# A change to a kernel

A Trainium2 kernel in Tile. Each change is traced through the code before it is run; then its result is given, and at the end why.

## The inputs

From the reference program:

~~~python
kernel_name = 'mk_recurrent_d1_jaxref_r2_63b9a3'
_drawn_inputs = setup_inputs
def setup_inputs(seed: int=0):
    np.random.seed(seed)
    _w = jnp.asarray
    def _L0_attn_setup():
        import jax, jax.numpy as jnp
        import numpy as np
        import math
        B, L, D, N = (8, 2048, 512, 16)
        key = jax.random.key(seed)
        k1, k2, k3, k4, k5, k6 = jax.random.split(key, 6)
        return {'x': jax.random.normal(k1, (B, L, D), dtype=jnp.float32), 'delta': jax.random.normal(k2, (D, N, 1), dtype=jnp.float32), 'alpha': jax.random.normal(k3, (D, N, 1), dtype=jnp.float32), 'beta': jax.random.normal(k4, (D, N, 1), dtype=jnp.float32), 'gamma': jax.random.normal(k5, (D, N), dtype=jnp.float32), 'omega': jax.random.normal(k6, (D,), dtype=jnp.float32)}
    _L0_attn_in = _L0_attn_setup()
    def _L0_ffn_setup():
        import jax, jax.numpy as jnp
        import numpy as np
        D_MODEL = 512
        NUM_EXPERTS = 8
        TOP_K = 2
        key = jax.random.key(seed)
        ks = jax.random.split(key, 5)
        scale = 1.0 / np.sqrt(D_MODEL)
        x = jax.random.normal(ks[0], (4, 1024, D_MODEL), dtype=jnp.float32)
        We = jax.random.uniform(ks[1], (NUM_EXPERTS, D_MODEL, D_MODEL), jnp.float32, -scale, scale)
        be = jax.random.uniform(ks[2], (NUM_EXPERTS, D_MODEL), jnp.float32, -scale, scale)
        Wg = jax.random.uniform(ks[3], (NUM_EXPERTS, D_MODEL), jnp.float32, -scale, scale)
        bg = jax.random.uniform(ks[4], (NUM_EXPERTS,), jnp.float32, -scale, scale)
        return {'x': x, 'We': We, 'be': be, 'Wg': Wg, 'bg': bg}
    _L0_ffn_in = _L0_ffn_setup()
    _d = {'L0_attn_x': _L0_attn_in['x'], 'L0_attn_delta': _L0_attn_in['delta'], 'L0_attn_alpha': _L0_attn_in['alpha'], 'L0_attn_beta': _L0_attn_in['beta'], 'L0_attn_gamma': _L0_attn_in['gamma'], 'L0_attn_omega': _L0_attn_in['omega'], 'L0_ffn_We': _L0_ffn_in['We'], 'L0_ffn_be': _L0_ffn_in['be'], 'L0_ffn_Wg': _L0_ffn_in['Wg'], 'L0_ffn_bg': _L0_ffn_in['bg']}
    _x0 = _d['L0_attn_x']
    _d['L0_attn_x'] = jax.random.normal(jax.random.fold_in(jax.random.key(seed), 1), (2, 4096, 512), dtype=_x0.dtype)
    del _x0
    return _d
def setup_inputs(seed=0):
    import zlib
    import numpy as np
    out = dict(_drawn_inputs(seed))
    spreads = {}
    factors = {'L0_ffn_be': 4.592}
    for name, (base, spread) in spreads.items():
        noise = np.random.default_rng([zlib.crc32(name.encode()), seed]).standard_normal(out[name].shape)
        drawn = base * np.exp(spread * noise) if base else spread * noise
        out[name] = jnp.asarray(drawn.astype(out[name].dtype))
    for name, factor in factors.items():
        out[name] = (out[name] * factor).astype(out[name].dtype)
    return out
~~~

## The kernel

This version passes the check below. Parts that the changes do not touch are left out, as marked.

~~~python
from contextlib import ExitStack
import concourse.bass as bass
import concourse.tile as tile
from concourse import mybir
from concourse.masks import make_identity
from concourse._compat import with_exitstack
FP = mybir.dt.float32
BF = mybir.dt.bfloat16
U32 = mybir.dt.uint32
I32 = mybir.dt.int32
AF = mybir.ActivationFunctionType
ALU = mybir.AluOpType
AX = mybir.AxisListType
P = 128
EPS = 1e-5
SX = 4
AHEAD = 6
NOWHERE = float(1 << 20)
class InOrder:
    def __init__(self, tc):
        self.tc = tc
        self.last = {}
        self.info = mybir.DependencyInfo(
            mybir.DependencyClass.NoSync, mybir.DependencyReason.SCHED_ONLY
# ... lines 25 to 27 left out
    def follow(self, made):
        before = self.last.get(made.ins.engine)
        if before is not None:
            self.tc.add_manual_dep(made.ins, before.name, self.info, reason="in order")
        self.last[made.ins.engine] = made.ins
        return made
class InOrderEngine:
    def __init__(self, order, engine):
        self.order = order
        self.engine = engine
    def __getattr__(self, name):
        make = getattr(self.engine, name)
        return lambda *args, **kwargs: self.order.follow(make(*args, **kwargs))
@with_exitstack
def tile_ssm_then_moe(
    ctx: ExitStack,
    tc: tile.TileContext,
    x: bass.AP,
    x_rev: bass.AP,
    params: bass.AP,
    omega: bass.AP,
    w_e: bass.AP,
    b_e: bass.AP,
    w_g: bass.AP,
    b_g: bass.AP,
    out: bass.AP,
    n_batch: int,
):
    nc = tc.nc
    C, _, D = x_rev.shape
    T = C * P
    NE = w_e.shape[0]
    KD = D // P
    N = params.shape[2] * P // D
    GD = P // N
    G = D // GD
    CB = C // n_batch
    NT = C + NE - 1
    QD = D // 4
    GQ = QD // GD
    NR = 4
    NP = GD // NR
    NS = 4
    TB = 4
    PSUM = bass.MemoryType.PSUM
    const = ctx.enter_context(tc.tile_pool(name="const", bufs=1))
# ... lines 74 to 97 stand in the diff
        q_chunk = abc.tile([P, G], FP)
        coef_p = abc.tile([P, G, NP], FP)
        stats = abc.tile([P, C, 4], FP)
# ... lines 101 to 266 stand in the diff
        ohs = [rtile("oh0", None, BF), rtile("oh1", None, BF)]
        tmp = rtile("tmp")
# ... lines 269 to 305 stand in the diff
            tot = ps_r.tile([P, C, NE], FP, tag="rt", name=f"tot{r}")
            io.tensor.matmul(
                tot.rearrange("p c e -> p (c e)"), ones, ohs[r].rearrange("p c e -> p (c e)"),
                start=True, stop=True,
            )
            io.vector.tensor_copy(by_e, tot.rearrange("p c e -> p e c"))
            io.vector.tensor_tensor_scan(
                upto.rearrange("p e c -> p (e c)"), mask.rearrange("p e c -> p (e c)"),
                by_e.rearrange("p e c -> p (e c)"), 0.0, ALU.mult, ALU.add,
            )
            n_t, ends, starts, one = (te[:, i, :] for i in range(4))
            io.vector.tensor_scalar(te_i, upto[:, :, C - 1], float(P - 1), None, ALU.add)
            io.vector.tensor_scalar(te_i, te_i, 7, None, ALU.arith_shift_right)
            io.vector.tensor_copy(n_t, te_i)
            io.vector.memset(one, 1.0)
# ... lines 321 to 332 stand in the diff
            pre = ps_r.tile([P, C, NE], FP, tag="rt", name=f"pre{r}")
            io.tensor.matmul(
                pre.rearrange("p c e -> p (c e)"), tri, ohs[r].rearrange("p c e -> p (c e)"),
                start=True, stop=True,
            )
# ... lines 338 to 394 stand in the diff
                io.tensor.transpose(pw[:, i, :], powers[:, i, 0:P], ident)
            w = work.tile([P, NS, P], FP, tag="w", bufs=1)
            io.vector.tensor_copy(w, pw)
            return w
        def states(u, w, decay):
            gs = slice(u * NS, (u + 1) * NS)
            ph = ps_w.tile([P, NS, NP, C], FP, tag="hw")
            for i in range(NS):
                g = u * NS + i
                for r in range(NR):
                    at = g % GQ * GD + r * NP
                    io.tensor.matmul(
                        ph[32 * r : 32 * r + 32, i, :, :], w[:, i, 32 * r : 32 * r + 32],
# ... lines 408 to 436 stand in the diff
                    ch = r * NP + d
                    for h in range(2):
                        half = slice(h * P // 2, (h + 1) * P // 2)
# ... lines 440 to 451 stand in the diff
            io.tensor.matmul(
                ps.rearrange("p c v -> p (c v)"), flip, stats.rearrange("p c v -> p (c v)"),
                start=True, stop=True,
            )
            sf = tmp.rearrange("p c e -> p (c e)")[:, 0 : 4 * C].rearrange("p (c v) -> p c v", v=4)
            io.vector.tensor_copy(sf, ps)
            io.sync.dma_start(
                out=s_dram[:, D : D + 4].rearrange("(c p) v -> p c v", p=P), in_=sf
            )
        w_all = big[:, 1:3, :].rearrange("p i (e k d) -> p (i e) k d", k=KD, d=D)
        def load_expert(e, half):
            ks = slice(half * KD // 2, (half + 1) * KD // 2)
            io.sync.dma_start(
# ... lines 465 to 470 stand in the diff
                out=s_dram[:, D * qi // 4 : D * (qi + 1) // 4].rearrange(
                    "(c p) d -> p c d", p=P
# ... lines 473 to 519 stand in the diff
            out=big[:, 4, 0 : NE * D].rearrange("p (e d) -> p e d", d=D),
            in_=b_e.to_broadcast([P, NE, D]),
        )
        for part in range(NC):
            store(3, part)
    with ExitStack() as cc:
        mp = cc.enter_context(tc.tile_pool(name="more", bufs=1))
        ps_t = cc.enter_context(tc.tile_pool(name="ps_t2", bufs=2, space=PSUM))
        ps_e = cc.enter_context(tc.tile_pool(name="ps_e", bufs=4, space=PSUM))
        w_sb = big[:, 1:3, :].rearrange("p i (e k d) -> p (i e) k d", k=KD, d=D)
        be_sb = big[:, 4, 0 : NE * D].rearrange("p (e d) -> p e d", d=D)
        spare = {4: NE * D, 3: 0, 0: 0}
        def buffers(n, region, width):
            at = spare[region]
            spare[region] = at + n * width
            assert spare[region] <= QD * C
            return [big[:, region, at + i * width : at + (i + 1) * width] for i in range(n)]
        FIRST = AHEAD + 1
        def more(n, width, name):
            return [mp.tile([P, width], FP, name=f"{name}{i}") for i in range(n)]
        xn_b = buffers(2, 4, D) + more(1, D, "xn")
        xnT_b = buffers(2, 4, D) + more(2, D, "xnT")
        yx_b = buffers(2, 4, 2 * D) + buffers(5, 3, 2 * D) + more(4, 2 * D, "yx")
        sg_b = buffers(4, 3, D + SX) + more(6, D + SX, "sg")
# ... lines 544 to 547 left out
        def gather(to, of, idx):
            io.gpsimd.indirect_dma_start(
                out=to, out_offset=None, in_=of,
                in_offset=bass.IndirectOffsetOnAxis(ap=idx, axis=0),
            )
        puts = []
        def scatter(to, r, j, of):
            put = io.gpsimd.indirect_dma_start(
                out=to, out_offset=bass.IndirectOffsetOnAxis(ap=o_idx[r][:, j : j + 1], axis=0),
                in_=of, in_offset=None, bounds_check=T - 1, oob_is_err=False,
            )
            for before in puts:
                tc.declare_no_dep(
                    put.ins, before.ins, reason="each token has one slot: other rows"
                )
            puts.append(put)
        held_e = {}
        def experts_of(r, j, engine):
            n = 4
            key = (r, j // n, engine)
            if key not in held_e:
                j0 = j // n * n
                j1 = min(j0 + n, NT)
                _, held_e[key] = nc.values_load_multi_w_load_instructions(
                    e_idx[r][0:1, j0:j1], engines=[engine], min_val=0, max_val=NE - 1,
                    skip_runtime_bounds_check_because="a count of NE - 1 comparisons",
                )
            return held_e[key][j % n]
        work_list = [(r, j) for r in range(2) for j in range(NT)]
# ... lines 577 to 581 left out
        def fetch(i):
            r, j = work_list[i]
            if r == 0 or j < FIRST:
                gather(x_of(i), x, x_idx[r][:, j : j + 1])
            if r == 1:
                gather(sg_b[j % len(sg_b)], s_dram[:, :], x_idx[r][:, j : j + 1])
        def fetch_first(i):
            r, j = work_list[i]
            gather(yx_b[i % len(yx_b)], yx_dram[:, :], x_idx[r][:, j : j + 1])
        def mean_of(i):
            m = sm[:, i % 6, :]
            io.vector.bn_stats(m[:, 0:6], x_of(i))
            io.vector.bn_aggr(m[:, 6:8], m[:, 0:6])
            io.scalar.activation(m[:, 8:9], m[:, 7:8], AF.Sqrt, bias=eps)
        def normalise(i):
            r, j = work_list[i]
            if r == 0:
                m = sm[:, i % 6, :]
                io.vector.reciprocal(m[:, 8:9], m[:, 8:9])
                mean, rstd = m[:, 6:7], m[:, 8:9]
            else:
                sg = sg_b[j % len(sg_b)]
                mean, rstd = sg[:, D + 2 : D + 3], sg[:, D + 3 : D + 4]
            io.vector.tensor_scalar(
                xn_b[i % len(xn_b)], x_of(i), mean, rstd, ALU.subtract, ALU.mult
            )
        def turn(i):
            xn = xn_b[i % len(xn_b)]
            pt = ps_t.tile([P, KD, P], FP)
            for k in range(KD):
                io.tensor.transpose(pt[:, k, :], xn[:, k * P : (k + 1) * P], ident)
            io.scalar.copy(xnT_b[i % len(xnT_b)], pt.rearrange("p k t -> p (k t)"))
        def expert(i):
            r, j = work_list[i]
            e = experts_of(r, j, mybir.EngineType.PE)
            xnT = xnT_b[i % len(xnT_b)]
            pe = ps_e.tile([P, D], FP, tag="pe")
            for k in range(KD):
                io.tensor.matmul(
                    pe, xnT[:, k * P : (k + 1) * P],
                    w_sb[:, bass.ds(e, 1), k, :].rearrange("p e d -> p (e d)"),
                    start=k == 0, stop=k == KD - 1,
                )
            return pe
        def bias_of(i):
            r, j = work_list[i]
            e = experts_of(r, j, mybir.EngineType.DVE)
            return be_sb[:, bass.ds(e, 1), :].rearrange("p e d -> p (e d)")
# ... lines 630 to 637 left out
        def take_first(i):
            w1, w2 = weights_of(i)
# ... lines 640 to 642 left out
        def add_bias(i):
            w1, w2 = weights_of(i)
            y = y_b[i % len(y_b)]
            io.vector.scalar_tensor_tensor(y, bias_of(i), w2, y, ALU.mult, ALU.add)
        def add_expert(i, pe):
            w1, w2 = weights_of(i)
# ... lines 649 to 665 left out
        held = None
# ... lines 667 to 701 left out
):
# ... lines 703 to 706 left out
    B, L, D = x.shape
    N = np.asarray(L0_attn_gamma).shape[-1]
    NE = np.asarray(L0_ffn_We).shape[0]
    C, KD = B * L // P, D // P
    def by_state(a):
        return np.asarray(a).reshape(D * N // P, P).T
    arrays = {
        "x": x.reshape(C * P, D),
        "x_rev": x.reshape(C, P, D)[:, ::-1, :],
        "params": np.stack(
            [by_state(a) for a in (L0_attn_delta, L0_attn_alpha, L0_attn_beta, L0_attn_gamma)],
            axis=1,
# ... lines 719 to 727 left out
    args = [
        nc.dram_tensor(k, a.shape, mybir.dt.from_np(a.dtype), kind="ExternalInput").ap()
        for k, a in arrays.items()
    ]
    args.append(nc.dram_tensor("out_0", (C * P, D), FP, kind="ExternalOutput").ap())
# ... lines 733 to 736 left out
~~~

## The check

Each version is built for the chip and then run in the instruction-level simulator with its race detector on. The run must end, and the outputs must be finite and agree with the reference within bounds. A version can fail by a data race, a semaphore race, a deadlock, NaN or inf, wrong values, a read of memory that it has not written, or a refusal by the build. The simulator fills memory that was never written with NaN and refuses most reads of bytes that still belong to an earlier tile. Tile gives a tile its slot at its first write; tiles of one tag take their slots in the order in which the code first writes them, while other ready work may be reordered; a deadlock over slots is found when the kernel is built.

## Change 1, to the kernel above

~~~diff
--- before.py
+++ after.py
@@ -74,24 +74,23 @@
     dram = ctx.enter_context(tc.tile_pool(name="dram", bufs=1, space=bass.MemoryType.DRAM))
     k_dram = dram.tile([D, 2 * P], FP)
     s_dram = dram.tile([T, D + SX], FP)
-    slot_dram = [dram.tile([NT * P, 1], FP, name=f"slot{r}") for r in range(2)]
     yx_dram = dram.tile([T, 2 * D], FP)
     ident = const.tile([P, P], FP)
     x_idx = [const.tile([P, NT], U32, name=f"x_idx{r}") for r in range(2)]
     o_idx = [const.tile([P, NT], U32, name=f"o_idx{r}") for r in range(2)]
     e_idx = [const.tile([P, NT], I32, name=f"e_idx{r}") for r in range(2)]
-    make_identity(nc, ident)
     eps = const.tile([P, 1], FP)
     io = InOrder(tc)
+    make_identity(io, ident)
     sm = const.tile([P, 6, 12], FP)
-    nc.gpsimd.memset(eps, EPS)
+    io.gpsimd.memset(eps, EPS)
     big = const.tile([P, 5, QD * C], FP)
     def bc(ap, *shape):
         return ap.to_broadcast(list(shape))
     with ExitStack() as ab:
         abc = ab.enter_context(tc.tile_pool(name="ab_const", bufs=1))
-        xn = big[:, 0:4, :].rearrange("p i (c d) -> p c i d", d=QD)
-        xs = [big[:, i, :].rearrange("p (c d) -> p d c", d=QD) for i in range(4)]
+        xn = big[:, 0:4, :].rearrange("p i (d c) -> p (i d) c", c=C)
+        xs = [big[:, i, :].rearrange("p (d c) -> p d c", c=C) for i in range(4)]
         steps = abc.tile([P, P + 1], FP)
         carry = abc.tile([P, NP * n_batch, CB], FP)
         lnq = abc.tile([P, G], FP)
@@ -101,166 +100,270 @@
         gate_b = abc.tile([P, NE], FP)
         flip = abc.tile([P, P], FP)
         logits = abc.tile([P, C, NE], FP)
-        ldk = ab.enter_context(tc.tile_pool(name="toep", bufs=TB))
-        state = ab.enter_context(tc.tile_pool(name="state", bufs=1))
+        toep_b = abc.tile([P, TB, GD, P], FP)
+        came_b = abc.tile([P, 2, NS * NP * C], FP)
         work = ab.enter_context(tc.tile_pool(name="ab_work", bufs=2))
-        nc.gpsimd.iota(
-            steps, pattern=[[1, P + 1]], base=0, channel_multiplier=0,
-            allow_small_or_imprecise_dtypes=True,
-        )
+        ps_w = ab.enter_context(tc.tile_pool(name="ps_w", bufs=1, space=PSUM))
+        ps_y = ab.enter_context(tc.tile_pool(name="ps_y", bufs=NR + 2, space=PSUM))
+        ps_r = ab.enter_context(tc.tile_pool(name="ps_r", bufs=1, space=PSUM))
+        def load_toep(g):
+            chans = slice(g * GD, (g + 1) * GD)
+            toep = toep_b[:, g % TB]
+            src = k_dram[chans, 0:P]
+            h = P // 2
+            for rows, cols in ((slice(h, P), slice(0, P)), (slice(0, h), slice(h, P))):
+                io.sync.dma_start(
+                    out=toep[rows, :, cols],
+                    in_=bass.AP(
+                        src.tensor, src.offset + h, [[1, h], [2 * P, GD], [1, cols.stop - cols.start]]
+                    ),
+                )
+            return toep
+        def powers_of(u):
+            gs = slice(u * NS, (u + 1) * NS)
+            powers = work.tile([P, NS, P + 1], FP, tag="powers")
+            io.gpsimd.tensor_tensor(
+                powers, bc(steps.unsqueeze(1), P, NS, P + 1),
+                bc(lnq[:, gs].unsqueeze(2), P, NS, P + 1), ALU.mult,
+            )
+            io.scalar.activation(powers, powers, AF.Exp)
+            return powers
+        def decay_of(u):
+            gs = slice(u * NS, (u + 1) * NS)
+            decay = work.tile([P, NS, NP * C], FP, tag="decay", bufs=1)
+            io.gpsimd.tensor_tensor(
+                decay, bc(carry.rearrange("p s c -> p (s c)").unsqueeze(1), P, NS, NP * C),
+                bc(q_chunk[:, gs].unsqueeze(2), P, NS, NP * C), ALU.mult,
+            )
+            return decay
         with ExitStack() as ph0:
             su = ph0.enter_context(tc.tile_pool(name="setup", bufs=1))
             xtp = ph0.enter_context(tc.tile_pool(name="xnT", bufs=2))
-            ps_t = ph0.enter_context(tc.tile_pool(name="ps_t", bufs=3, space=PSUM))
-            ps_k = ph0.enter_context(tc.tile_pool(name="ps_k", bufs=1, space=PSUM))
-            ps_g = ph0.enter_context(tc.tile_pool(name="ps_g", bufs=2, space=PSUM))
-            def late(i, n, m):
-                return big[:, i, (C - n) * QD : (C - n) * QD + m]
             LC = 4
-            xt_b = [big[:, 4, i * LC * D : (i + 1) * LC * D] for i in range(3)]
-            ex_b = [big[:, 4, (3 * LC + 2 * i) * D : (3 * LC + 2 * i + 2) * D] for i in range(2)]
-            coef_w = late(0, 16, G * 32).rearrange("p (g j) -> p g j", j=32)
-            xnT_b = [late(2, 16, KD * LC * P), late(3, 16, KD * LC * P)]
-            kp = late(1, 8, KD * 2 * P).rearrange("p (k m) -> p k m", k=KD)
+            NQ = C // LC
+            NX = 4
+            xt_b = [
+                big[:, 4, i * LC * D : (i + 1) * LC * D].rearrange("p (c d) -> p c d", d=D)
+                for i in range(NX)
+            ]
+            def load(q):
+                io.sync.dma_start(
+                    out=xt_b[q % NX], in_=x_rev[q * LC : (q + 1) * LC].rearrange("c p d -> p c d")
+                )
             par = su.tile([P, 4, G], FP)
             om = su.tile([P, KD], FP)
             wg_sb = su.tile([P, KD, 32], FP)
-            nc.gpsimd.memset(wg_sb, 0.0)
-            nc.sync.dma_start(out=par, in_=params)
-            nc.sync.dma_start(out=om, in_=omega)
-            nc.sync.dma_start(out=wg_sb[:, :, 0:NE], in_=w_g)
-            nc.sync.dma_start(out=gate_b, in_=b_g.to_broadcast([P, NE]))
+            io.sync.dma_start(out=par, in_=params)
+            load(0)
+            io.gpsimd.memset(wg_sb, 0.0)
+            io.sync.dma_start(out=om, in_=omega)
+            io.sync.dma_start(out=wg_sb[:, :, 0:NE], in_=w_g)
+            io.sync.dma_start(out=gate_b, in_=b_g.to_broadcast([P, NE]))
+            load(1)
+            load(2)
+            io.gpsimd.iota(
+                steps, pattern=[[1, P + 1]], base=0, channel_multiplier=0,
+                allow_small_or_imprecise_dtypes=True,
+            )
+            own = su.tile([P, GD], FP)
+            io.gpsimd.memset(own, 1.0)
+            io.gpsimd.affine_select(
+                out=own, in_=own, compare_op=ALU.is_ge, fill=0.0,
+                base=0, pattern=[[-N, GD]], channel_multiplier=1,
+            )
+            io.gpsimd.affine_select(
+                out=own, in_=own, compare_op=ALU.is_ge, fill=0.0,
+                base=N - 1, pattern=[[N, GD]], channel_multiplier=-1,
+            )
+            coef_w = toep_b[:, 0:2].rearrange("p b h t -> p (b h t)").rearrange(
+                "p (g j) -> p g j", j=32
+            )
+            io.gpsimd.memset(coef_w, 0.0)
             pa = su.tile([P, 2, G], FP)
             q = su.tile([P, G], FP)
             coef = su.tile([P, G], FP)
-            nc.scalar.activation(pa, par[:, 0:2, :], AF.Sigmoid)
-            nc.vector.tensor_mul(q, pa[:, 0, :], pa[:, 1, :])
-            nc.vector.tensor_scalar(q, q, -1.0, 1.0, ALU.mult, ALU.add)
-            nc.scalar.activation(lnq, q, AF.Ln)
-            nc.vector.tensor_mul(coef, pa[:, 0, :], par[:, 2, :])
-            nc.vector.scalar_tensor_tensor(
+            io.scalar.activation(pa, par[:, 0:2, :], AF.Sigmoid)
+            io.vector.tensor_mul(q, pa[:, 0, :], pa[:, 1, :])
+            io.vector.tensor_scalar(q, q, -1.0, 1.0, ALU.mult, ALU.add)
+            io.scalar.activation(lnq, q, AF.Ln)
+            io.vector.tensor_mul(coef, pa[:, 0, :], par[:, 2, :])
+            io.vector.scalar_tensor_tensor(
                 coef, par[:, 3, :], float(N) ** -0.5, coef, ALU.mult, ALU.mult
             )
-            own = su.tile([P, GD], FP)
-            nc.gpsimd.memset(own, 1.0)
-            nc.gpsimd.affine_select(
-                out=own, in_=own, compare_op=ALU.is_ge, fill=0.0,
-                base=0, pattern=[[-N, GD]], channel_multiplier=1,
-            )
-            nc.gpsimd.affine_select(
-                out=own, in_=own, compare_op=ALU.is_ge, fill=0.0,
-                base=N - 1, pattern=[[N, GD]], channel_multiplier=-1,
-            )
-            nc.gpsimd.memset(coef_w, 0.0)
+            def stats_of(q):
+                st = xtp.tile([P, LC, 6], FP, tag="st")
+                for i in range(LC):
+                    io.vector.bn_stats(st[:, i, :], xt_b[q % NX][:, i, :])
+                    io.vector.bn_aggr(stats[:, q * LC + i, 2:4], st[:, i, :])
+            stats_of(0)
             for a in range(NR):
-                nc.gpsimd.tensor_tensor(
+                io.gpsimd.tensor_tensor(
                     coef_w.rearrange("p (b a) j -> p a b j", a=NR)[:, a, :, a * GD : (a + 1) * GD],
                     bc(own.unsqueeze(1), P, G // NR, GD),
                     bc(coef.rearrange("p (b a) -> p a b", a=NR)[:, a, :].unsqueeze(2), P, G // NR, GD),
                     ALU.mult,
                 )
-            nc.gpsimd.memset(kp, 0.0)
-            k_ps = ps_k.tile([P, KD, P], FP)
+            k_ps = ps_r.tile([P, KD, P], FP, tag="rt", name="k_ps")
             for dt in range(KD):
                 for h in range(2):
-                    ex = ex_b[h].rearrange("p (j a t) -> p j a t", j=NR, a=2)
+                    ex = toep_b[:, 2 + h].rearrange("p h t -> p (h t)").rearrange(
+                        "p (j a t) -> p j a t", j=NR, a=2
+                    )
                     rates = lnq.rearrange("p (k j a) -> p k j a", k=KD, j=NR)[
                         :, dt, :, 2 * h : 2 * h + 2
                     ]
-                    nc.gpsimd.tensor_tensor(
+                    (io.vector if h == 0 else io.gpsimd).tensor_tensor(
                         ex, bc(steps[:, 0:P].unsqueeze(1).unsqueeze(1), P, NR, 2, P),
                         bc(rates.unsqueeze(3), P, NR, 2, P), ALU.mult,
                     )
                     flat = ex.rearrange("p j a t -> p (j a t)")
-                    nc.scalar.activation(flat, flat, AF.Exp)
+                    io.scalar.activation(flat, flat, AF.Exp)
                     for a in range(2):
                         for j in range(NR):
                             g = dt * 16 + j * 4 + 2 * h + a
-                            nc.tensor.matmul(
+                            io.tensor.matmul(
                                 k_ps[32 * j : 32 * j + 32, dt, :], coef_w[:, g, :], ex[:, j, a, :],
                                 start=h == 0 and a == 0, stop=h == 1 and a == 1,
                             )
-            nc.vector.tensor_copy(kp[:, :, P - 1 : 2 * P - 1], k_ps)
-            nc.vector.tensor_add(kp[:, :, P - 1], kp[:, :, P - 1], om)
-            nc.sync.dma_start(out=k_dram.rearrange("(dt p) m -> p dt m", p=P), in_=kp)
-            nc.scalar.activation(q_chunk, lnq, AF.Exp, scale=float(P))
+            io.scalar.activation(q_chunk, lnq, AF.Exp, scale=float(P))
+            kp = came_b.rearrange("p b (k m) -> p (b k) m", m=2 * P)
+            io.gpsimd.memset(kp, 0.0)
             own_p = su.tile([P, NP], FP)
-            nc.gpsimd.tensor_add(own_p, own[:, 0:NP], own[:, NP : 2 * NP])
+            io.gpsimd.tensor_add(own_p, own[:, 0:NP], own[:, NP : 2 * NP])
             for i in range(2, NR):
-                nc.gpsimd.tensor_add(own_p, own_p, own[:, i * NP : (i + 1) * NP])
-            nc.gpsimd.tensor_tensor(
+                io.gpsimd.tensor_add(own_p, own_p, own[:, i * NP : (i + 1) * NP])
+            io.gpsimd.tensor_tensor(
                 coef_p, bc(own_p.unsqueeze(1), P, G, NP), bc(coef.unsqueeze(2), P, G, NP), ALU.mult
             )
-            nc.gpsimd.memset(carry, 1.0)
-            nc.gpsimd.memset(carry[:, :, 0:1], 0.0)
-            nc.gpsimd.memset(flip, 0.0)
-            nc.gpsimd.affine_select(
-                out=flip, in_=flip, compare_op=ALU.not_equal, fill=1.0,
-                base=1 - P, pattern=[[1, P]], channel_multiplier=1,
-            )
-            for c in range(0, C, LC):
-                if c == C - 24:
-                    xt_b, xnT_b = xt_b[0:2], [xt_b[2], big[:, 4, 3 * LC * D : 4 * LC * D]]
-                xt = xt_b[c // LC % len(xt_b)].rearrange("p (c d) -> p c d", d=D)
-                nc.sync.dma_start(out=xt, in_=x_rev[c : c + LC].rearrange("c p d -> p c d"))
-                st = xtp.tile([P, LC, 6], FP, tag="st")
-                for i in range(LC):
-                    nc.vector.bn_stats(st[:, i, :], xt[:, i, :])
-                    nc.vector.bn_aggr(stats[:, c + i, 2:4], st[:, i, :])
-                rstd = stats[:, c : c + LC, 3]
-                nc.scalar.activation(rstd, rstd, AF.Sqrt, bias=eps)
-                nc.vector.reciprocal(rstd, rstd)
-                xnT = xnT_b[c // LC % 2].rearrange("p (k c t) -> p k c t", k=KD, c=LC)
-                for i in range(LC):
-                    engine = nc.gpsimd if i == LC - 1 else nc.vector
-                    engine.tensor_scalar(
-                        xn[:, c + i, :, :], xt[:, i, :].rearrange("p (i d) -> p i d", d=QD),
-                        stats[:, c + i, 2:3], stats[:, c + i, 3:4], ALU.subtract, ALU.mult,
+            io.vector.tensor_copy(kp[:, :, P - 1 : 2 * P - 1], k_ps)
+            io.vector.tensor_add(kp[:, :, P - 1], kp[:, :, P - 1], om)
+            io.sync.dma_start(out=k_dram.rearrange("(dt p) m -> p dt m", p=P), in_=kp)
+            nmr_b = [su.tile([P, LC], FP, name=f"nmr{i}") for i in range(2)]
+            def root(q):
+                rstd = stats[:, q * LC : (q + 1) * LC, 3]
+                io.scalar.activation(rstd, rstd, AF.Sqrt, bias=eps)
+            def rest(q):
+                mean, rstd = (stats[:, q * LC : (q + 1) * LC, i] for i in (2, 3))
+                io.vector.reciprocal(rstd, rstd)
+                io.vector.scalar_tensor_tensor(
+                    nmr_b[q % 2], mean, -1.0, rstd, ALU.mult, ALU.mult
+                )
+            def apply(q, i, engine):
+                c = q * LC + i
+                mean, rstd = stats[:, c, 2:3], stats[:, c, 3:4]
+                to, of = xn[:, :, c], xt_b[q % NX][:, i, :]
+                if engine is io.scalar:
+                    engine.activation(
+                        to, of, AF.Identity, bias=nmr_b[q % 2][:, i : i + 1], scale=rstd
                     )
-                    pt = ps_t.tile([P, KD, P], FP, tag="pt")
-                    for k in range(KD):
-                        nc.tensor.transpose(pt[:, k, :], xn[:, c + i, k, :], ident)
-                    nc.scalar.copy(xnT[:, :, i, :], pt)
-                lq = ps_g.tile([P, P], FP, tag="lq")
+                else:
+                    engine.tensor_scalar(to, of, mean, rstd, ALU.subtract, ALU.mult)
+            def turn_chunk(q, i):
+                pt = ps_y.tile([P, KD, P], FP, tag="py", name="pt")
+                for k in range(KD):
+                    io.tensor.transpose(
+                        pt[:, k, :], xn[:, k * P : (k + 1) * P, q * LC + i], ident
+                    )
+                io.scalar.copy(xt_b[q % NX][:, i, :], pt.rearrange("p k t -> p (k t)"))
+            def gate(q):
+                xnT = xt_b[q % NX].rearrange("p c (k t) -> p c k t", k=KD)
+                lq = ps_y.tile([P, P], FP, tag="py", name="lq")
                 for k in range(KD):
                     for i in range(LC):
-                        nc.tensor.matmul(
-                            lq[32 * i : 32 * i + 32, :], wg_sb[:, k, :], xnT[:, k, i, :],
+                        io.tensor.matmul(
+                            lq[32 * i : 32 * i + 32, :], wg_sb[:, k, :], xnT[:, i, k, :],
                             start=k == 0, stop=k == KD - 1,
                         )
                 lqs = xtp.tile([P, P], FP, tag="lqs")
-                nc.scalar.copy(lqs, lq)
-                lt = ps_t.tile([P, LC, 32], FP, tag="pt")
-                nc.tensor.transpose(lt.rearrange("p c j -> p (c j)"), lqs, ident)
-                nc.vector.tensor_add(
-                    logits[:, c : c + LC, :], lt[:, :, 0:NE], bc(gate_b.unsqueeze(1), P, LC, NE)
-                )
+                io.scalar.copy(lqs, lq)
+                return lqs
+            def gate_end(q, lqs):
+                lt = ps_y.tile([P, LC, 32], FP, tag="py", name="lt")
+                io.tensor.transpose(lt.rearrange("p c j -> p (c j)"), lqs, ident)
+                io.vector.tensor_add(
+                    logits[:, q * LC : (q + 1) * LC, :], lt[:, :, 0:NE],
+                    bc(gate_b.unsqueeze(1), P, LC, NE),
+                )
+            lqs_of = {}
+            toeps, powers = {}, {}
+            root(0)
+            rest(0)
+            for q in range(NQ + 2):
+                if q + 1 < NQ:
+                    stats_of(q + 1)
+                if q < NQ:
+                    apply(q, 0, io.vector)
+                    apply(q, 1, io.scalar)
+                    apply(q, 2, io.gpsimd)
+                    if q % 2 == 1:
+                        apply(q, 3, io.gpsimd)
+                if 1 <= q <= NQ:
+                    for i in range(LC):
+                        turn_chunk(q - 1, i)
+                if q >= 2:
+                    gate_end(q - 2, lqs_of.pop(q - 2))
+                if q + 1 < NQ:
+                    root(q + 1)
+                    rest(q + 1)
+                if q < NQ and q % 2 == 0:
+                    apply(q, 3, io.scalar)
+                if 1 <= q <= NQ:
+                    lqs_of[q - 1] = gate(q - 1)
+                if q + 3 < NQ:
+                    load(q + 3)
+                elif q + 3 == NQ:
+                    for b in range(TB):
+                        io.gpsimd.memset(toep_b[0 : P // 2, b, :, 0 : P // 2], 0.0)
+                    toeps = {g: load_toep(g) for g in range(TB - 1)}
+                if q == 3:
+                    io.gpsimd.memset(carry, 1.0)
+                    io.gpsimd.memset(carry[:, :, 0:1], 0.0)
+                    io.gpsimd.memset(
+                        came_b.rearrange("p b (i s c) -> p (b i) s c", s=n_batch, c=CB)[:, :, :, 0:1],
+                        0.0,
+                    )
+                if q == 5:
+                    io.gpsimd.memset(flip, 0.0)
+                    io.gpsimd.affine_select(
+                        out=flip, in_=flip, compare_op=ALU.not_equal, fill=1.0,
+                        base=1 - P, pattern=[[1, P]], channel_multiplier=1,
+                    )
+                if q == NQ - 1:
+                    for u in range(2):
+                        powers[u] = powers_of(u)
         rt = ab.enter_context(tc.tile_pool(name="route", bufs=1))
+        rt2 = ab.enter_context(tc.tile_pool(name="route2", bufs=3))
         def rtile(name, shape=None, dt=FP):
             return rt.tile(shape or [P, C, NE], dt, name=name)
         iota_e = rtile("iota_e", [P, NE])
-        iota_f = rtile("iota_f", [P, P])
+        iota_s = rtile("iota_s", [P, P], BF)
+        iota_f = rtile("iota_f", [P, NT])
         mask = rtile("mask", [P, NE, C], BF)
         tri = rtile("tri", [P, P], BF)
         ones = rtile("ones", [P, P], BF)
-        token = rtile("token", [P, C])
-        nc.gpsimd.iota(
+        back = rtile("back", [P, 1])
+        io.gpsimd.iota(
             iota_e, pattern=[[1, NE]], base=-NE, channel_multiplier=0,
             allow_small_or_imprecise_dtypes=True,
         )
-        nc.gpsimd.iota(
-            iota_f, pattern=[[1, P]], base=0, channel_multiplier=0,
+        io.gpsimd.memset(ones, 1.0)
+        io.gpsimd.memset(mask, 1.0)
+        io.gpsimd.memset(mask[:, :, 0:1], 0.0)
+        decay = {0: decay_of(0)}
+        io.gpsimd.iota(
+            iota_f, pattern=[[1, NT]], base=0, channel_multiplier=0,
             allow_small_or_imprecise_dtypes=True,
         )
-        nc.gpsimd.iota(
-            token, pattern=[[P, C]], base=P - 1, channel_multiplier=-1,
+        io.gpsimd.iota(
+            iota_s, pattern=[[1, P]], base=0, channel_multiplier=0,
             allow_small_or_imprecise_dtypes=True,
         )
-        nc.gpsimd.memset(mask, 1.0)
-        nc.gpsimd.memset(mask[:, :, 0:1], 0.0)
-        nc.gpsimd.memset(ones, 1.0)
-        nc.gpsimd.memset(tri, 1.0)
-        nc.gpsimd.affine_select(
+        io.gpsimd.iota(
+            back, pattern=[[1, 1]], base=P - 1, channel_multiplier=-1,
+            allow_small_or_imprecise_dtypes=True,
+        )
+        io.gpsimd.memset(tri, 1.0)
+        io.gpsimd.affine_select(
             out=tri, in_=tri, compare_op=ALU.is_gt, fill=0.0,
             base=0, pattern=[[1, P]], channel_multiplier=-1,
         )
@@ -269,37 +372,38 @@
         tmp2 = logits
         tops = [rtile("top0", [P, C]), rtile("top1", [P, C])]
         first = rtile("first", [P, C])
-        slots = [rtile(f"slots{r}", [P, C], U32) for r in range(2)]
+        lo = [rtile(f"lo{r}", [P, C]) for r in range(2)]
+        hi = [rtile(f"hi{r}", [P, C]) for r in range(2)]
+        i32 = rtile("i32", [P, 2, C], I32)
         te = rtile("te", [P, 5, NE])
         te_i = rtile("te_i", [P, NE], I32)
-        ef = rtile("ef", [P, NT])
-        by_slot = rtile("by_slot", [P, P])
-        nc.gpsimd.memset(ef, NOWHERE)
-        for r in range(2):
-            nc.sync.dma_start(out=slot_dram[r].rearrange("(p j) o -> p (j o)", j=NT), in_=ef)
-        def top2():
-            for r in range(2):
-                top, oh = tops[r], ohs[r]
-                io.vector.tensor_reduce(top, logits, AX.X, ALU.max)
-                io.vector.tensor_tensor(
-                    oh, logits, bc(top.unsqueeze(2), P, C, NE), ALU.is_equal
-                )
+        ef = rtile("ef", [P, 2, NT])
+        ts = rtile("ts", [P, 2, NT])
+        def top2(r):
+            top, oh = tops[r], ohs[r]
+            io.vector.tensor_reduce(top, logits, AX.X, ALU.max)
+            io.vector.tensor_tensor(oh, logits, bc(top.unsqueeze(2), P, C, NE), ALU.is_equal)
+            io.vector.scalar_tensor_tensor(
+                tmp, oh, -float(NE), bc(iota_e.unsqueeze(1), P, C, NE), ALU.mult, ALU.add
+            )
+            io.vector.tensor_reduce(first, tmp, AX.X, ALU.min)
+            io.vector.tensor_scalar(first, first, float(NE), None, ALU.add)
+            io.vector.tensor_tensor(
+                oh, bc(iota_e.unsqueeze(1), P, C, NE), bc(first.unsqueeze(2), P, C, NE),
+                ALU.is_equal,
+            )
+            if r == 0:
                 io.vector.scalar_tensor_tensor(
-                    tmp, oh, -float(NE), bc(iota_e.unsqueeze(1), P, C, NE), ALU.mult, ALU.add
-                )
-                io.vector.tensor_reduce(first, tmp, AX.X, ALU.min)
-                io.vector.tensor_scalar(first, first, float(NE), None, ALU.add)
-                io.vector.tensor_tensor(
-                    oh, bc(iota_e.unsqueeze(1), P, C, NE), bc(first.unsqueeze(2), P, C, NE),
-                    ALU.is_equal,
-                )
-                if r == 0:
-                    io.vector.scalar_tensor_tensor(
-                        logits, oh, -3.0e38, logits, ALU.mult, ALU.add
-                    )
-            io.vector.tensor_sub(first, tops[0], tops[1])
-            io.scalar.activation(stats[:, :, 0], first, AF.Sigmoid)
-            io.scalar.activation(stats[:, :, 1], first, AF.Sigmoid, scale=-1.0)
+                    logits, oh, -3.0e38, logits, ALU.mult, ALU.add
+                )
+            else:
+                io.vector.tensor_sub(first, tops[1], tops[0])
+                io.scalar.activation(first, first, AF.Exp)
+        def weights():
+            w1, w2 = stats[:, :, 0], stats[:, :, 1]
+            io.vector.tensor_scalar(w1, first, 1.0, None, ALU.add)
+            io.vector.reciprocal(w1, w1)
+            io.vector.tensor_mul(w2, w1, first)
         by_e = tmp.rearrange("p c e -> p (c e)").rearrange("p (e c) -> p e c", e=NE)
         upto = tmp2.rearrange("p c e -> p (c e)").rearrange("p (e c) -> p e c", e=NE)
         def count(r):
@@ -321,12 +425,13 @@
             io.vector.tensor_tensor_scan(ends, one, n_t, 0.0, ALU.mult, ALU.add)
             io.vector.tensor_sub(starts, ends, n_t)
             io.vector.tensor_scalar(starts, starts, float(P), None, ALU.mult)
-            io.vector.memset(ef, 0.0)
+            row = ef[:, 0, :]
+            io.vector.memset(row, 0.0)
             for e in range(NE - 1):
                 io.vector.scalar_tensor_tensor(
-                    ef, iota_f[:, 0:NT], ends[:, e : e + 1], ef, ALU.is_ge, ALU.add
-                )
-            io.vector.tensor_copy(e_idx[r], ef)
+                    row, iota_f, ends[:, e : e + 1], row, ALU.is_ge, ALU.add
+                )
+            io.vector.tensor_copy(e_idx[r], row)
             io.vector.tensor_sub(upto, upto, by_e)
             io.vector.tensor_add(upto, upto, bc(starts.unsqueeze(2), P, NE, C))
         def place(r):
@@ -338,57 +443,44 @@
             io.vector.tensor_add(tmp, pre, upto.rearrange("p e c -> p c e"))
             io.vector.tensor_mul(tmp, tmp, ohs[r])
             io.vector.tensor_reduce(first, tmp, AX.X, ALU.add)
-            io.vector.tensor_copy(slots[r], first)
-        kept = {0: [], 1: []}
-        def tell(r, c):
-            put = io.gpsimd.indirect_dma_start(
-                out=slot_dram[r][:, :],
-                out_offset=bass.IndirectOffsetOnAxis(ap=slots[r][:, c : c + 1], axis=0),
-                in_=token[:, c : c + 1], in_offset=None, bounds_check=NT * P - 1, oob_is_err=False,
-            )
-            for before in kept[r]:
-                tc.declare_no_dep(put.ins, before.ins, reason="each token has its own slot")
-            kept[r].append(put)
-        def read_slots(r):
-            get = io.sync.dma_start(
-                out=by_slot[0:NT, :], in_=slot_dram[r].rearrange("(j p) o -> j (p o)", p=P)
-            )
-            data = mybir.DependencyInfo(mybir.DependencyClass.Sync, mybir.DependencyReason.DATA)
-            for put in kept[r]:
-                tc.add_manual_dep(get.ins, put.ins.name, data, reason="all slots are told")
-        def index(r):
-            ts = ps_r.tile([P, NT], FP, tag="rt", name=f"ts{r}")
-            io.tensor.transpose(ts, by_slot[0:NT, :], ident[0:NT, 0:NT])
-            io.vector.tensor_copy(o_idx[r], ts)
-            io.vector.tensor_scalar(x_idx[r], ts, float(T - 1), None, ALU.min)
-        ps_w = ab.enter_context(tc.tile_pool(name="ps_w", bufs=1, space=PSUM))
-        ps_y = ab.enter_context(tc.tile_pool(name="ps_y", bufs=NR + 2, space=PSUM))
-        ps_r = ab.enter_context(tc.tile_pool(name="ps_r", bufs=1, space=PSUM))
-        adds = state.tile([P, NS * NP, n_batch, CB], FP)
-        nc.gpsimd.memset(adds[:, :, :, 0:1], 0.0)
-        def load_toep(g):
-            chans = slice(g * GD, (g + 1) * GD)
-            toep = ldk.tile([P, GD, P], FP, tag="toep")
-            src = k_dram[chans, 0:P]
-            io.sync.dma_start(
-                out=toep,
-                in_=bass.AP(src.tensor, src.offset, [[1, P], [2 * P, GD], [1, P]]),
-            )
-            return toep
-        def powers_of(u):
-            gs = slice(u * NS, (u + 1) * NS)
-            powers = work.tile([P, NS, P + 1], FP, tag="powers")
-            io.gpsimd.tensor_tensor(
-                powers, bc(steps.unsqueeze(1), P, NS, P + 1),
-                bc(lnq[:, gs].unsqueeze(2), P, NS, P + 1), ALU.mult,
-            )
-            io.scalar.activation(powers, powers, AF.Exp)
-            decay = work.tile([P, NS, NP * C], FP, tag="decay", bufs=1)
-            io.gpsimd.tensor_tensor(
-                decay, bc(carry.rearrange("p s c -> p (s c)").unsqueeze(1), P, NS, NP * C),
-                bc(q_chunk[:, gs].unsqueeze(2), P, NS, NP * C), ALU.mult,
-            )
-            return powers, decay
+            io.vector.tensor_copy(i32[:, 0, :], first)
+            io.vector.tensor_scalar(i32[:, 1, :], i32[:, 0, :], 127, None, ALU.bitwise_and)
+            io.vector.tensor_copy(lo[r], i32[:, 1, :])
+            io.vector.tensor_scalar(i32[:, 1, :], i32[:, 0, :], 7, None, ALU.arith_shift_right)
+            io.vector.tensor_copy(hi[r], i32[:, 1, :])
+        tabs, made = {}, []
+        def make(r, c):
+            at = rt2.tile([P, P], BF, tag="at")
+            io.vector.tensor_scalar(at, iota_s, lo[r][:, c : c + 1], None, ALU.is_equal)
+            val = rt2.tile([P, 2, NT], BF, tag="val")
+            for f, value, engine in ((0, float(c + 1), io.vector), (1, back, io.gpsimd)):
+                engine.tensor_scalar(
+                    val[:, f, :], iota_s[:, 0:NT], hi[r][:, c : c + 1], value,
+                    ALU.is_equal, ALU.mult,
+                )
+            made.append((r, c, at, val))
+        def put():
+            while made:
+                r, c, at, val = made.pop(0)
+                if c == 0:
+                    tabs[r] = ps_r.tile([P, 2, NT], FP, tag="rt", name=f"tab{r}")
+                io.tensor.matmul(
+                    tabs[r].rearrange("p f j -> p (f j)"), at,
+                    val.rearrange("p f j -> p (f j)"), start=c == 0, stop=c == C - 1,
+                )
+        def table_end(r):
+            io.vector.tensor_copy(ts, tabs[r])
+            row, none = ef[:, 0, :], ef[:, 1, :]
+            io.vector.scalar_tensor_tensor(
+                row, ts[:, 0, :], float(P), ts[:, 1, :], ALU.mult, ALU.add
+            )
+            io.vector.tensor_scalar(x_idx[r], row, float(-P), 0.0, ALU.add, ALU.max)
+            io.vector.tensor_scalar(
+                none, ts[:, 0, :], 0.0, NOWHERE + P, ALU.is_equal, ALU.mult
+            )
+            io.vector.scalar_tensor_tensor(
+                o_idx[r], row, float(-P), none, ALU.add, ALU.add
+            )
         def turn_powers(u, powers):
             pw = ps_w.tile([P, NS, P], FP, tag="hw")
             for i in range(NS):
@@ -408,29 +500,29 @@
                         xs[g // GQ][:, at : at + NP, :], start=True, stop=True,
                     )
             by_seq = ph.rearrange("p i d (b c) -> p (i d) b c", b=n_batch)
+            s = came_b[:, u % 2, :]
             io.vector.tensor_mul(
-                adds[:, :, :, 1:CB], by_seq[:, :, :, 0 : CB - 1],
+                s.rearrange("p (d b c) -> p d b c", b=n_batch, c=CB)[:, :, :, 1:CB],
+                by_seq[:, :, :, 0 : CB - 1],
                 bc(
                     coef_p[:, gs, :].rearrange("p g d -> p (g d)").unsqueeze(2).unsqueeze(3),
                     P, NS * NP, n_batch, CB - 1,
                 ),
             )
-            s = work.tile([P, NS, NP, C], FP, tag="s")
             io.vector.tensor_tensor_scan(
-                s.rearrange("p i d c -> p (i d c)"), decay.rearrange("p i c -> p (i c)"),
-                adds.rearrange("p d b c -> p (d b c)"), 0.0, ALU.mult, ALU.add,
-            )
-            return s
-        def outputs_begin(u, powers, s):
-            pys = [ps_y.tile([P, NS, NP, C], FP, tag="py", name=f"py{r}") for r in range(NR)]
+                s, decay.rearrange("p i c -> p (i c)"), s, 0.0, ALU.mult, ALU.add
+            )
+            return s.rearrange("p (i d c) -> p i d c", i=NS, d=NP)
+        def banks():
+            return [ps_y.tile([P, NS, NP, C], FP, tag="py", name=f"py{r}") for r in range(NR)]
+        def from_states(pys, powers, s, first):
             for i in range(NS):
                 for r in range(NR):
                     io.tensor.matmul(
                         pys[r][:, i, :, :], powers[32 * r : 32 * r + 32, i, 1 : P + 1],
-                        s[32 * r : 32 * r + 32, i, :, :], start=i == 0, stop=False,
+                        s[32 * r : 32 * r + 32, i, :, :], start=first and i == 0, stop=False,
                     )
-            return pys
-        def outputs(u, i, pys, toep):
+        def from_chunks(u, i, pys, toep, first):
             g = u * NS + i
             for r in range(NR):
                 for d in range(NP):
@@ -440,12 +532,13 @@
                         io.tensor.matmul(
                             pys[r][half, i, d, :], toep[:, ch, half],
                             xs[g // GQ][:, g % GQ * GD + ch, :],
-                            start=False, stop=i == NS - 1 and d == NP - 1,
+                            start=first and i == 0 and d == 0,
+                            stop=i == NS - 1 and d == NP - 1,
                         )
         def outputs_end(u, sq, pys):
             to = sq.rearrange("p c (s i r d) -> p s r i d c", i=NS, r=NR, d=NP)
             for r in range(NR):
-                copy = io.scalar.copy if r < NR - 1 else io.vector.tensor_copy
+                copy = io.vector.tensor_copy if r == 1 else io.scalar.copy
                 copy(to[:, u * NS % GQ // NS, r], pys[r])
         def keep_stats():
             ps = ps_r.tile([P, C, 4], FP, tag="rt", name="ps_stats")
@@ -465,6 +558,8 @@
                 out=w_all[:, e, ks], in_=w_e[e].rearrange("(k p) h -> p k h", p=P)[:, ks]
             )
         NC = 8
+        def sq_of(qi):
+            return big[:, (4, 0, 4, 0)[qi], :].rearrange("p (c d) -> p c d", d=QD)
         def store(qi, part):
             cs = slice(part * C // NC, (part + 1) * C // NC)
             io.sync.dma_start(
@@ -473,47 +568,57 @@
                 )[:, cs],
                 in_=sq_of(qi)[:, cs],
             )
-        def sq_of(qi):
-            return big[:, (4, 0, 4, 0)[qi], :].rearrange("p (c d) -> p c d", d=QD)
         between = {}
         def at(n, f, *args):
             between.setdefault(n, []).append((f, args))
-        at(0, top2)
         for r in range(2):
-            at(3 + 4 * r, count, r)
-            at(5 + 4 * r, place, r)
+            at(r, top2, r)
+            at((2, 29)[r], count, r)
+            at((3, 30)[r], place, r)
             for c in range(C):
-                at(6 + 22 * r + c // 3, tell, r, c)
-            at(31 + 22 * r, read_slots, r)
-            at(35 + 22 * r, index, r)
-        at(12, keep_stats)
+                at((4, 31)[r] + c // 3, make, r, c)
+            for n in range(C // 3 + 1):
+                at((5, 32)[r] + n, put)
+            at((6, 33)[r] + C // 3, table_end, r)
+        at(1, weights)
+        at(57, keep_stats)
         for e in range(NE):
             for half in range(2):
                 at(GQ * 2 + 1 + 4 * e + 2 * half, load_expert, e, half)
         for qi in range(3):
             for part in range(NC):
                 at(GQ * (qi + 1) + 2 + part, store, qi, part)
-        toeps = {g: load_toep(g) for g in range(TB - 1)}
-        powers, decay, s_in = {}, {}, {}
+        came = {}
         for u in range(2):
-            powers[u], decay[u] = powers_of(u)
-            s_in[u] = states(u, turn_powers(u, powers[u]), decay[u])
+            w = turn_powers(u, powers[u])
+            if u not in decay:
+                decay[u] = decay_of(u)
+            came[u] = states(u, w, decay[u])
         for u in range(G // NS):
-            pys = outputs_begin(u, powers.pop(u), s_in.pop(u))
-            ahead = u + 2 if (u + 2) * NS < G else None
+            pys = banks()
+            ahead = u + 2 if u + 2 < G // NS else None
+            late = 2 if u == 0 else 0
             for i in range(NS):
                 g = u * NS + i
+                if i == late:
+                    from_states(pys, powers.pop(u), came.pop(u), u > 0)
+                    if ahead:
+                        powers[ahead] = powers_of(ahead)
+                        decay[ahead] = decay_of(ahead)
                 if g + TB - 1 < G:
                     toeps[g + TB - 1] = load_toep(g + TB - 1)
-                if ahead and i == 0:
-                    powers[ahead], decay[ahead] = powers_of(ahead)
-                if ahead and i == 2:
+                if ahead and i == late // 2 + 2:
                     w = turn_powers(ahead, powers[ahead])
-                outputs(u, i, pys, toeps.pop(g))
-                for f, args in between.pop(g, []):
+                todo = between.pop(g, [])
+                todo.sort(key=lambda job: job[0] is not put)
+                while todo and todo[0][0] is put:
+                    todo.pop(0)
+                    put()
+                from_chunks(u, i, pys, toeps.pop(g), u == 0)
+                for f, args in todo:
                     f(*args)
             if ahead:
-                s_in[ahead] = states(ahead, w, decay[ahead])
+                came[ahead] = states(ahead, w, decay[ahead])
             outputs_end(u, sq_of(u * NS // GQ), pys)
         assert not between, between
         io.sync.dma_start(
~~~

### Trace

1. Hunks in order.
- Hunk 1: drops `slot_dram`. `make_identity` and the `eps` memset go through `io`. `xn`/`xs` become (d c) views.
- Hunk 2: adds `toep_b` and `came_b`, and opens the PSUM pools early. Setup borrows `toep_b`/`came_b`. The normalise loop is pipelined over 4 `xt_b` buffers. Route constants are new.
- Hunk 3: `lo`, `hi`, `i32`, `ef`, `ts`, and `top2(r)` with `weights`.
- Hunk 4: the `row` view in `count`.
- Hunk 5: slot tables by matmul (`make`, `put`, `table_end`) replace the DRAM scatter.
- Hunks 6 and 7: in-place scan, `from_states`/`from_chunks`, one copy engine changed.
- Hunks 8 and 9: the `between` schedule and the main loop.

2. Sizes. D=512, C=64, G=64, GD=8, QD=128, GQ=16, NT=71, CB=32. SBUF bytes per partition, padded to 32:
- const: 163840 + 512 + 6·288 + 32 + 288 = 166400.
- ab_const: 544+512+256+256+512+1024+32+512+2048+16384+4096 = 26176.
- ab_work: 4160+2048+2048 = 8256. Subtotal 200832.
- setup and xnT: 2720+1216, giving 204768.
- route: 32+256+288+1024+256+256+32, ohs 2048, tmp 2048, tops 512, first 256, lo/hi 1024, i32 512, te 160, te_i 32, ef 576, ts 576 = 9888. route2: 3·(256+288) = 1632. Total 212352.

The Trainium skill's SBUF page gives 224 KiB less 16 KiB, which is 212992 bytes. The margin is a few hundred bytes. It fits, narrowly.

3. PSUM. `ps_w` 1 + `ps_y` 6 + `ps_r` 1 = 8 banks. `pt` is 4·128 floats, one bank; `k_ps` is one bank; `tab` is 142 floats. All eight are used and none is oversubscribed.

4. Borrowed buffers. `coef_w` needs 64·32 = 2048 floats and `toep_b[:, 0:2]` holds 2048. Each `ex` needs 4·2·128 = 1024, one toep slot. `kp` needs 4·256 = 1024 and `came_b` holds 1024. Is anything overwritten early? The toep memsets and first loads come at q=13, after the `k_ps` matmuls. The `came_b` zeros come at q=3, after the `k_dram` store. Tile sees both as accesses to the same tile.

5. Normalise loop. `load(0..2)` come first, then at q=0 `load(3)` goes to `xt_b[3]`. At q=1 `turn_chunk(0,i)` overwrites `xt_b[0]`; its last raw reader is `apply(0,3,io.scalar)` at q=0, already written in the code. `gate(0)` reads, then `load(4)` refills slot 0. At q=8, `apply(8,3)` runs after `rest(9)`, but `nmr_b` alternates, so `nmr_b[0]` still holds chunk group 8. At q=15 `apply(15,3)` is on gpsimd. At q=16 there is `turn_chunk(15)`, `gate_end(14)`, `gate(15)`; q=17 does `gate_end(15)`. Every logits row is written. The ACT form is x·rstd − mean·rstd, the same value up to rounding.

6. `gate` indexing. `pt[:, k, :]` goes into the row as (k t), and `xnT[:, i, k, :]` reads the same order. The four i write four different quadrants of `lq`, so `start` at k==0 clears only its own quadrant's bits. `wg_sb` is memset before its DMA in the order written. `eps` precedes `root(0)`.

7. Toeplitz. Previously toep[s,ch,t] = k_dram[ch, s+t]. Rows 64..127: offset 64 + (s−64) + t = s+t. Rows 0..63, cols 64..127: 64 + s + (t−64) = s+t. The missing block has s+t ≤ 126, below `P - 1` = 127 where the kernel starts, so zero is right. `toep_b[0 : P // 2, b, :, 0 : P // 2]` is zeroed for all four slots and no later load touches it. The highest element is 64+63+127 = 254 < 256. `load_toep(g+3)` refills slot (g−1)%4, whose matmuls stand earlier.

8. In-place scan. Does column 0 of each sequence stay zero when the scan writes over it? `carry[:, :, 0:1]` is 0, so decay is 0 and the output is 0·prev + 0 = 0. The multiply rewrites 1:CB each time. Slot u%2 is rewritten by `states(u+2)` after `from_states(u)`. Output and input coincide exactly, element by element. The question closes.

9. Accumulation flags for u=0. `from_chunks` at i=0, d=0 has start on both halves, partitions 0-63 and 64-127, which clears the whole bank's bits for each r. The next writes, at d=1 and i=1, meet clear bits and overwrite. At i=2 `from_states(..., u > 0)` has start False: it adds on i=0,1 and overwrites the clear i=2,3. Chunks i=2,3 then add. This follows the PSUM page of the Trainium skill on a matmul without `first_mm`. For u>0 the start is at `from_states` i==0 and chunks never start. Both are sound.

10. Slots of tags, looking for a deadlock.
- `powers` (2): tile 2 is written at u=0, i=2, after `from_states` has used tile 0; its turn is at i = 2//2+2 = 3. For u>0 they are at i=0 and i=2.
- `decay` (1): `decay_of(1)` follows `states(0)`, and `decay_of(u+2)` follows `states(u+1)`.
- `w`, `hw` (1): each is read before the next write.
- `py` (6): four per u, copied before the next `banks()` tiles are written.
- `rt` (1): tot0 at g=2, pre0 at 3, tab0 5..27, tot1 29, pre1 30, tab1 32..54, stats 57. No overlap.

Each engine follows written order, so no cycle forms.

11. `make`/`put`. r=0: make at 4+c//3 (4..25), three tiles for bufs=3. The puts at 5..26 are sorted before `from_chunks` and the makes, so the three are drained before three more. `made` for c=63 is put at 26 and `table_end(0)` is at 27. r=1: 31..52, 32..53, 54. The last `between` key is 63 (load_expert e=7), so `assert not between` holds.

12. Table values. bf16 holds 0..127, c+1 ≤ 64 and back = 127−p exactly. A slot takes one token, so tab is exact: row = 128(c+1)+127−p, less 128 gives token 128c+127−p, the reversed order. An empty slot gives row 0, so x_idx = max(−128,0) = 0 and o_idx = −128+2^20+128 = NOWHERE, dropped by `bounds_check=T - 1`. Token 0's rows are written, so padding gathers read finite data. Do the scalar operands agree? The gpsimd work touches SBUF only.

13. `top2` and `weights`. `top2(1)` at g=1 ends with `first` = exp(t1−t0) ≤ 1; `weights` follows in the same list: 1/(1+f) and f/(1+f), the two sigmoids. `logits` is reused as `upto` only at g=2. `keep_stats` at 57 uses `tmp` after `place(1)` at 30.

14. `engine is io.scalar` and `make_identity(io, ident)` rest on the `InOrder` lines and a helper that are left out; what is printed shows `io.gpsimd`, `io.scalar` and the rest resolving.

15. Weighing. No fault was found. The riskiest access is `from_chunks` opening the u=0 banks ahead of `from_states`, closed by `start=first and i == 0 and d == 0` on both halves. Residual risk lies in the narrow SBUF margin and the helper given `io`. The forecast is a pass.

Verdict before the run: it passes the check (chance of passing: 83 in 100).

### Result

The version passed the check. It also gave the right result on a Trainium2 chip.

## Why change 1 passed

A near version deadlocked:

~~~text
DeadlockException: Deadlock detected!
Tile powers_1360 (needed by I-1361, InstTensorTensor from kernel.py::40) is waiting for a slot of tag 'powers' (without tag= or offset=, a tile's tag is its name) of pool 'ab_work' (bufs=2); all of that tag's slots are held by powers_1206, powers_1209.
If the tiles on a line above must be live at the same time, raise bufs= for their tag or give some of them another tag.
  line 840, in kernel: with tile.TileContext(nc) as tc:
~~~

From that version to this one:

~~~diff
--- before.py
+++ after.py
@@ -521,6 +521,5 @@
                     io.tensor.matmul(
                         pys[r][:, i, :, :], powers[32 * r : 32 * r + 32, i, 1 : P + 1],
-                        s[32 * r : 32 * r + 32, i, :, :], start=first and i == 0,
-                        stop=not first and i == NS - 1,
+                        s[32 * r : 32 * r + 32, i, :, :], start=first and i == 0, stop=False,
                     )
         def from_chunks(u, i, pys, toep, first):
@@ -535,5 +534,5 @@
                             xs[g // GQ][:, g % GQ * GD + ch, :],
                             start=first and i == 0 and d == 0,
-                            stop=not first and i == NS - 1 and d == NP - 1,
+                            stop=i == NS - 1 and d == NP - 1,
                         )
         def outputs_end(u, sq, pys):
@@ -582,5 +581,5 @@
                 at((5, 32)[r] + n, put)
             at((6, 33)[r] + C // 3, table_end, r)
-        at(4, weights)
+        at(1, weights)
         at(57, keep_stats)
         for e in range(NE):
@@ -598,15 +597,16 @@
         for u in range(G // NS):
             pys = banks()
-            if u:
-                from_states(pys, powers.pop(u), came.pop(u), True)
             ahead = u + 2 if u + 2 < G // NS else None
-            if ahead:
-                powers[ahead] = powers_of(ahead)
-                decay[ahead] = decay_of(ahead)
+            late = 2 if u == 0 else 0
             for i in range(NS):
                 g = u * NS + i
+                if i == late:
+                    from_states(pys, powers.pop(u), came.pop(u), u > 0)
+                    if ahead:
+                        powers[ahead] = powers_of(ahead)
+                        decay[ahead] = decay_of(ahead)
                 if g + TB - 1 < G:
                     toeps[g + TB - 1] = load_toep(g + TB - 1)
-                if ahead and i == 2:
+                if ahead and i == late // 2 + 2:
                     w = turn_powers(ahead, powers[ahead])
                 todo = between.pop(g, [])
@@ -618,6 +618,4 @@
                 for f, args in todo:
                     f(*args)
-            if u == 0:
-                from_states(pys, powers.pop(u), came.pop(u), False)
             if ahead:
                 came[ahead] = states(ahead, w, decay[ahead])
~~~

The place most easily broken is the two-slot `powers` tag at u = 0. `powers[0]` and `powers[1]` are made in setup and fill both slots. The late-states order puts `from_states(0)`, the last reader of `powers[0]`, after two Toeplitz rounds.

The kernel holds because, at `if i == late:` with `late` = 2, `from_states(pys, powers.pop(u), came.pop(u), u > 0)` is written before `powers[ahead] = powers_of(ahead)`. The transposes reading tile 2 come only at i = `late // 2 + 2` = 3.

The near version called `powers_of(ahead)` before the i loop and `turn_powers` at i = 2, and left `from_states(..., False)` until after the loop. The write of tile 2 needed a slot that `from_states(0)` had to free. On the in-order tensor queue, that call stood behind transposes that read tile 2.

The message names tag `powers` of pool `ab_work` (bufs=2), an `InstTensorTensor` waiting, and two holders. That they are `powers[0]` and `powers[1]` is likely, as the names are not mapped to u. The deciding rule comes from the message and the check text: a tile needs a free slot at its first write. The near version gave no program; this version also ran right on the chip.

The trace in hindsight. Step 10 decided it: "tile 2 is written at u=0, i=2, after `from_states` has used tile 0; its turn is at i = 2//2+2 = 3". That is the protecting order.

Its closing words are false as a reason: "Each engine follows written order, so no cycle forms". The near version used the same `io` order and formed a cycle, because its tensor queue had the transposes that need the new tile ahead of the last reader of the old one.

Recounted, step 2's total of 212352 bytes holds, as do the `between` keys up to 63. The build settles the SBUF and PSUM space. The passes settle step 14, which rested on left-out `InOrder` lines and the unprinted identity helper. Step 15 ranked the PSUM opening riskiest and left out the `powers` slots. Step 1 has two slips that do not bear on the result. Of the route constants only `iota_s` and `back` are new names, since `iota_e`, `iota_f`, `mask`, `tri` and `ones` stood before. In `outputs_end` two copies change engine, r = 1 to vector and r = 3 to scalar.

To carry over. When a change delays the last reader of a tile whose tag has all its slots live, check that this reader is written before the first write of the next tile of that tag, and before any instruction on the reader's in-order engine that needs the new tile.
